# A change to a kernel

A Trainium2 kernel in raw Bass. Each change is traced through the code before it is run; then its result is given, and at the end why.

## The inputs

The reference program's inputs, by name, type and shape:

~~~text
x: float32 [4, 512, 512]
ctx_1024: float32 [4, 512, 256]
L0_xattn_in_proj_w: float32 [512, 256]
L0_xattn_conv_w: float32 [512, 4]
L0_xattn_conv_b: float32 [512]
L0_xattn_x_proj_w: float32 [48, 512]
L0_xattn_dt_proj_w: float32 [512, 16]
L0_xattn_dt_proj_b: float32 [512]
L0_xattn_A_log: float32 [512, 16]
L0_xattn_D: float32 [512]
L0_ffn_wa: float32 [512, 16]
L0_ffn_rg: float32 [16, 512, 256]
L0_ffn_rgb: float32 [16, 256]
L0_ffn_rw1: float32 [16, 512, 256]
L0_ffn_rb1: float32 [16, 256]
L0_ffn_rw2: float32 [16, 256, 512]
L0_ffn_rb2: float32 [16, 512]
L0_ffn_sg: float32 [2, 512, 256]
L0_ffn_sgb: float32 [2, 256]
L0_ffn_sw1: float32 [2, 512, 256]
L0_ffn_sb1: float32 [2, 256]
L0_ffn_sw2: float32 [2, 256, 512]
L0_ffn_sb2: float32 [2, 512]
~~~

## The kernel

This version passes the check below. Parts that the changes do not touch are left out, as marked.

~~~python
from contextlib import ExitStack
import concourse.bass as bass
from concourse import mybir
F32 = mybir.dt.float32
F32R = mybir.dt.float32r
I32 = mybir.dt.int32
U32 = mybir.dt.uint32
ALU = mybir.AluOpType
ACT = mybir.ActivationFunctionType
AX_X = mybir.AxisListType.X
P = 128
BANK = 512
B, L, D = 4, 512, 512
DM, DI, DS, DR, DC = 256, 512, 16, 16, 4
E, SH, F, TOPK = 16, 2, 256, 2
T = B * L
NT = T // P
LT = L // P
EC = DI // P
KC = D // P
MC = DM // P
FC = F // P
STEPS = B * DS
NBLK = (T * TOPK + E * (P - 1)) // P
SLOTS = 3
RING = 4
XD = DR + 2 * DS
EPS = 1e-5
def kernel_body(nc, x, ctx_t, in_proj_t, conv_w, conv_b, x_proj_t, dt_proj_t, dt_b,
                               a_log, d_skip, wa, r_up, r_b1, r_down, r_b2, s_up, s_bg, s_b1,
                               s_down, s_b2, out):
    xn_dram = nc.dram_tensor("xn_scratch", [T + P, D], F32, kind="Internal").ap()
    pair_dram = nc.dram_tensor("pair_of_slot", [NBLK * P, 2], F32, kind="Internal").ap()
    with ExitStack() as ctx:
        def sb(name, shape, dt=F32):
            return ctx.enter_context(nc.sbuf_tensor(name, shape, dt))
        def sem(name):
            return ctx.enter_context(nc.semaphore(name))
        ps = ctx.enter_context(nc.psum_tensor("ps", [P, 8, BANK], F32))
        r0 = sb("r0", [P, 10240])
        with ExitStack() as first:
            mem = first.enter_context(nc.sbuf_tensor("mem", [P, 3 * EC * T], F32))
            acc = first.enter_context(nc.sbuf_tensor("acc", [P, NT, DI], F32))
        split = sb("split", [P, 3 * EC * T])
        split_acc = sb("split_acc", [P, NT * DI])
        ru, rd, rt = (mem[:, i * EC * T:(i + 1) * EC * T] for i in range(3))
        split_u, split_d, split_t = (split[:, i * EC * T:(i + 1) * EC * T] for i in range(3))
        def view(region, start, *shape):
            n = 1
            for s in shape:
                n *= s
            v = region[:, start:start + n]
            if len(shape) == 2:
                v = v.rearrange("p (a b) -> p a b", b=shape[1])
            if len(shape) == 3:
                v = v.rearrange("p (a b c) -> p a b c", b=shape[1], c=shape[2])
            return v
        ctx_sb = view(rt, 0, MC, T)
        inp_sb = view(rt, MC * T, MC, DI)
# ... lines 60 to 68 left out
        PROJ_BANK = DT_BANK = (0, 1, 4, 5)
        TURN_BANK = (6, 7, 2, 3)
# ... lines 71 to 73 left out
        SIDE, LAST = LT - 2, LT - 1
        SUMS = (LT - 1) + (LT - 2)
        PRODS = 1 + 2
        PAIRS = STEPS // 2
        BPAIRS = DS // 2
# ... lines 79 to 81 left out
        SIDE_BANK = (4, 5, 6, 7)
        x_head, x_rest = (tuple(view(split_d, (2 * i + part) * KC * L, KC, L) for i in range(2)) for part in range(2))
        sup_raw = view(ru, SH * KC * 2 * F, SH, KC * 2 * F).rearrange("p s (k f) -> p s k f", k=KC)
        sup_head, sup_rest = (view(split_u, part * SH * KC * 2 * F, SH, KC * 2 * F).rearrange("p s (k f) -> p s k f", k=KC)
                              for part in range(2))
        sdown_raw = view(rt, SH * FC * D, SH, FC * D).rearrange("p s (c d) -> p s c d", c=FC)
        sdown_head, sdown_rest = (view(split_t, part * SH * FC * D, SH, FC * D).rearrange("p s (c d) -> p s c d", c=FC)
                                  for part in range(2))
        sy_raw = view(rt, 2 * SH * FC * D + SH * FC * L, SH * FC, L)
        sy_head, sy_rest = (view(split_t, 2 * SH * FC * D + part * SH * FC * L, SH * FC, L) for part in range(2))
        def one_pass(ap):
            return ap.bitcast(F32R)
        UP = KC * 2 * F
        up_w = view(r0, 0, SLOTS, UP)
        b1_w = view(r0, SLOTS * UP, SLOTS, 2 * F)
        xg = view(r0, 10240 - RING * D, RING, D)
        B2_AT = EC * T - E // 2 * D
        UPS_AT = B2_AT + E * D
        LATE_AT = UPS_AT + 2 * 2 * UP
        down_w = view(mem, 0, SLOTS, FC * D).rearrange("p s (c d) -> p s c d", c=FC)
        hb = view(mem, SLOTS * FC * D, 2, 2 * F)
        b2_all = view(mem, B2_AT, E, D)
        up_head, up_rest = (tuple(view(split, UPS_AT + (2 * half + part) * UP, KC, 2 * F) for half in range(2)) for part in range(2))
        xg_head, xg_rest = (view(split, LATE_AT + part * 2 * D, 2, D) for part in range(2))
        hy_head, hy_rest = (view(split, LATE_AT + 4 * D + part * 2 * F, 2, F) for part in range(2))
        hg = view(mem, LATE_AT + 4 * D + 4 * F, 2, F)
        hy = view(mem, LATE_AT + 4 * D + 6 * F, 2, F)
        dw_head, dw_rest = (view(split_acc, part * RING * FC * D, RING, FC * D) for part in range(2))
        ident = sb("ident", [P, P])
        before = sb("before", [P, P])
        ones = sb("ones", [P, P])
        xproj_sb = sb("xproj_sb", [P, EC, XD])
        dtproj_sb = sb("dtproj_sb", [DR, DI])
        convw_sb = sb("convw_sb", [P, EC, DC])
        convb_sb = sb("convb_sb", [P, EC])
        dtb_sb = sb("dtb_sb", [P, EC])
        dskip_sb = sb("dskip_sb", [P, EC])
        nega = sb("nega", [P, EC, DS])
        bc = sb("bc", [P, NT, XD])
        bcol = sb("bcol", [P, LT - 1, 2])
        wa_raw = sb("wa_raw", [P, KC, E])
        wa_rest = sb("wa_rest", [P, KC, E])
        wa_head = sb("wa_head", [P, KC, E])
        sbg_sb = sb("sbg_sb", [P, SH, FC])
        sb1_sb = sb("sb1_sb", [P, SH, FC])
# ... lines 127 to 170 left out
        blk_load = sb("blk_load", [P, NBLK], I32)
        blk_slot = sb("blk_slot", [P, NBLK], I32)
        pair_r = sb("pair_r", [NBLK, P, 2])
        ids = sb("ids", [P, NBLK], U32)
# ... lines 175 to 189 left out
        blkc_made blkm_made new_made run_made blocks_ready pair_made ids_stored ids_loaded idst_ready ids_ready
        base_stored pad_stored
        sh_ready sg_ready sy_ready syh_made syr_made suph_made supr_made sdh_made sdr_made wah_made war_made xr_made scores_ready scores_copied logits_copied so_ready so_added
        up_0 up_1 up_2 up_3 down_0 down_1 down_2 down_3 xg_0 xg_1 xg_2 xg_3 xgt_ready xgt_copied h_ready
        hb_ready hg_ready hy_ready hyt_ready hyt_copied hyr_made xgr_made uph_made upr_made_v upr_made_p dwh_made dwr_made o_ready yb_ready y_ready y_even y_odd
        """.split()
        S = {n: sem(n) for n in names}
        def tile(tensor, t):
            return tensor[:, bass.ds(t, 1)].rearrange("p o n -> p (o n)")
        def since(eng, semaphore, count):
            if not (isinstance(count, int) and count <= 0):
                eng.wait_ge(semaphore, count)
        def wait_apart(eng, semaphore, count):
            eng.wait_ge(semaphore, count)
            eng.sem_inc(S["waits_passed"], 1)
        def up_half(slot_j, which):
            return up_w[:, bass.ds(slot_j, 1), which * (UP // 2):(which + 1) * (UP // 2)].rearrange("p o (k f) -> p (o k) f", f=2 * F)
        block = ctx.enter_context(nc.Block())
        ds = bass.ds
        @block.sync
        def _(sp):
            s = S
            sp.dma_start(inp_sb, in_proj_t).then_inc(s["loaded_first"], 16)
            sp.dma_start(convw_sb[:], conv_w).then_inc(s["loaded_first"], 16)
            sp.dma_start(convb_sb[:], conv_b).then_inc(s["loaded_first"], 16)
            for b in range(B):
                sp.dma_start(ctx_sb[:, :, b * L:(b + 1) * L], ctx_t[:, :, b * L:(b + 1) * L]).then_inc(s[f"ctx_{b}"], 16)
            sp.dma_start(xproj_sb[:], x_proj_t).then_inc(s["loaded_scan"], 16)
            sp.dma_start(dtproj_sb[:], dt_proj_t).then_inc(s["loaded_scan"], 16)
            sp.dma_start(dtb_sb[:], dt_b).then_inc(s["loaded_scan"], 16)
            sp.dma_start(dskip_sb[:], d_skip).then_inc(s["loaded_scan"], 16)
            sp.dma_start(nega[:], a_log).then_inc(s["loaded_scan"], 16)
# ... lines 222 to 246 left out
            def load(weights, r_weights, loaded, j, r):
                e = sp.value_load(blk_e[0:1, ds(j, 1)], min_val=0, max_val=E - 1)
                new = sp.value_load(blk_load[0:1, ds(j, 1)], min_val=0, max_val=1)
                slot_j = sp.value_load(blk_slot[0:1, ds(j, 1)], min_val=0, max_val=SLOTS - 1)
                sp.dma_start(weights[:, ds(slot_j, 1)], r_weights[ds(e, 1)].rearrange("e p n -> p e n"), cond=new).then_inc(s[f"{loaded}_{r}"], 16)
                if loaded == "down":
                    sp.dma_start(b1_w[:, ds(slot_j, 1)], r_b1[ds(e, 1)].unsqueeze(0).to_broadcast([P, 1, 2 * F]),
                                 cond=new).then_inc(s[f"down_{r}"], 16)
            def load_up(j, r):
                if not isinstance(j, int) or j >= SLOTS:
                    wait_apart(sp, s["upr_made_v"], j - SLOTS + 1)
                    wait_apart(sp, s["upr_made_p"], j - SLOTS + 1)
                load(up_w, r_up, "up", j, r)
            def load_down(j, r):
                if not isinstance(j, int) or j >= SLOTS:
                    wait_apart(sp, s["dwr_made"], j - SLOTS + 1)
                    wait_apart(sp, s["hb_ready"], j - SLOTS + 1)
                load(down_w, r_down, "down", j, r)
            for j in range(SLOTS):
                load_up(j, j)
            sp.wait_ge(s["sh_ready"], SH * FC * (B - 1))
# ... lines 268 to 289 left out
        def _(pool):
# ... lines 291 to 319 left out
            def less_lost(b):
                pool.wait_ge(s["lost_made"], b + 1)
                pool.wait_ge(s["relu_made"], EC * (b + 1))
                d = delta[:, :, b * L:(b + 1) * L]
                pool.tensor_tensor(d, d, e_abs[:, b % 2], ALU.subtract).then_inc(s["relu_less"], 1)
            def delta_u(b):
                pool.wait_ge(s["delta_ready"], b + 1)
                pool.wait_ge(s["xd_ready"], b + 1)
                pool.wait_ge(s["dskip_made"], EC * (b + 1))
                pool.tensor_tensor(u[:, b], delta[:, :, b * L:(b + 1) * L], u[:, b], ALU.mult).then_inc(s["du_made"], 1)
            def rstd_first(b):
                pool.wait_ge(s["ln1_var"], b + 1)
                since(pool, s["gate_ready"], EC * b)
                pool.tensor_tensor(rstd[:], var_eps[:], minus_half[:], ALU.pow).then_inc(s["ln1_rstd"], 1)
# ... lines 334 to 343 left out
            def columns(b, step_pair):
                q = b * BPAIRS + step_pair
                since(pool, s["dbut_ready"], LAST * 2 * q)
                pool.tensor_copy(bcol[:], bc[:, b * LT:b * LT + LAST, ds(2 * step_pair + DR, 2)]).then_inc(s["bcol_ready"], 1)
            def turned_products(b, n, half, step_pair):
                k = b * DS + n
                if half == 0:
                    wait_apart(pool, s["bcol_ready"], b * BPAIRS + step_pair + 1)
                if not (isinstance(k, int) and k < 2):
                    wait_apart(pool, s["dbu_ready"], EC * (k - 1))
                for lt in range(LAST):
                    pool.tensor_scalar(dbu_t[:, half, lt], du_t[:, b * LT + lt], bcol[:, lt, half:half + 1],
                                       1.0, ALU.mult, ALU.mult).then_inc(s["dbut_ready"], 1)
            def add_even(b, step_pair):
                q = b * BPAIRS + step_pair
                wait_apart(pool, s["prod_made"], PRODS * q + 1)
                since(pool, s["prod_added"], PRODS * q)
                pool.tensor_tensor(acc[:, b * LT + LAST], acc[:, b * LT + LAST], prod[0], ALU.add).then_inc(s["prod_added"], 1)
            def add_odd(b, step_pair):
                q = b * BPAIRS + step_pair
                wait_apart(pool, s["prod_made"], PRODS * q + 2)
                if isinstance(step_pair, int) and step_pair == 0:
                    since(pool, s["side_added"], b)
                    pool.tensor_copy(side, prod[1]).then_inc(s["prod_added"], 1)
                else:
                    since(pool, s["prod_added"], PRODS * (q - 1) + 2)
                    pool.tensor_tensor(side, side, prod[1], ALU.add).then_inc(s["prod_added"], 1)
                wait_apart(pool, s["prod_made"], PRODS * q + 3)
                since(pool, s["prod_added"], PRODS * q + 1)
                pool.tensor_tensor(acc[:, b * LT + LAST], acc[:, b * LT + LAST], prod[2], ALU.add).then_inc(s["prod_added"], 1)
            def add_side(b):
                pool.wait_ge(s["mac_done"], SUMS * (b + 1) * BPAIRS)
                pool.wait_ge(s["prod_added"], PRODS * (b + 1) * BPAIRS)
                pool.tensor_tensor(acc[:, b * LT + SIDE], acc[:, b * LT + SIDE], side, ALU.add).then_inc(s["side_added"], 1)
# ... lines 378 to 415 left out
            def rstd_second(b):
                pool.wait_ge(s["ln2_var"], b + 1)
                pool.tensor_tensor(rstd2[:], var_eps2[:], minus_half[:], ALU.pow).then_inc(s["ln2_rstd"], 1)
            def base(b):
                for lt in range(LT):
                    t = b * LT + lt
                    pool.wait_ge(s["xn_ready"], t + 1)
                    pool.tensor_tensor(acc[:, t], acc[:, t], xn[b % 2][:, lt], ALU.add).then_inc(s["base_xn"], 1)
                    pool.wait_ge(s["base_xn"], t + 1)
                    pool.tensor_tensor(acc[:, t], acc[:, t], sb2_sb[:, 0], ALU.add).then_inc(s["base_ready"], 1)
            def rest(to, value, head, made):
                pool.tensor_tensor(one_pass(to), value, head, ALU.subtract).then_inc(s[made], 1)
            pool.wait_ge(s["wah_made"], 1)
            rest(wa_rest[:], wa_raw[:], wa_head[:], "war_made")
# ... lines 430 to 450 left out
            for k in range(TOPK):
                for t in range(NT):
                    pool.indirect_dma_start(out=pair_dram, out_offset=bass.IndirectOffsetOnAxis(slot[:, k, t:t + 1], 0),
                                            in_=pair[:, k, t, :], in_offset=None).then_inc(s["ids_stored"], 16)
            def store_base(t):
                pool.wait_ge(s["so_added"], t + 1)
                pool.dma_start(out[t * P:(t + 1) * P, :], acc[:, t]).then_inc(s["base_stored"], 16)
            for t in range(NT - LT):
                store_base(t)
            pool.wait_ge(s["ids_ready"], 1)
            pool.wait_ge(s["xn_even_stored"], 16 * NT // 2)
            pool.wait_ge(s["xn_odd_stored"], 16 * NT // 2)
            pool.wait_ge(s["pad_stored"], 16 * 2)
            def fetch(j):
                pool.indirect_dma_start(out=xg[:, j % RING], out_offset=None, in_=xn_dram,
                                        in_offset=bass.IndirectOffsetOnAxis(ids[:, j:j + 1], 0)).then_inc(
                                            s[f"xg_{j % RING}"], 16)
            def rest_of_up(j):
                slot_j = pool.value_load(blk_slot[0:1, j:j + 1], min_val=0, max_val=SLOTS - 1)
                pool.wait_ge(s["uph_made"], 2 * j + 2)
                pool.tensor_tensor(one_pass(up_rest[j % 2][:, KC // 2:KC]), up_half(slot_j, 1), up_head[j % 2][:, KC // 2:KC],
                                   ALU.subtract).then_inc(s["upr_made_p"], 1)
            for j in range(RING):
                fetch(j)
            rest_of_up(0)
            for t in range(NT - LT, NT):
                store_base(t)
            pool.wait_ge(s["ids_ready"], 2)
            pool.wait_ge(s["base_stored"], 16 * NT)
            BEHIND = 4
            for i in range(NBLK + BEHIND):
                if 0 < i < NBLK:
                    rest_of_up(i)
                if i + RING < NBLK:
                    pool.wait_ge(s["xgt_ready"], i + 1)
                    fetch(i + RING)
# ... lines 487 to 490 left out
                if j > 0:
                    pool.wait_ge(s["y_even" if j % 2 else "y_odd"], 16 * ((j + 1) // 2))
                pool.indirect_dma_start(out=out, out_offset=bass.IndirectOffsetOnAxis(ids[:, j:j + 1], 0),
                                        in_=y_sb[:, j % 2], in_offset=None, compute_op=ALU.add).then_inc(
                                            s["y_odd" if j % 2 else "y_even"], 16)
# ... lines 496 to 498 left out
        def _(act):
# ... lines 500 to 506 left out
            def last_tap(i):
                act.wait_ge(s["proj_ready"], i + 1)
                since(act, s["u_ready"], i - 3)
                act.activation(conv[:, i % 4], ps[:, PROJ_BANK[i % 4]], ACT.Identity, bias=convb_sb[:, i % EC:i % EC + 1],
                               scale=convw_sb[:, i % EC, DC - 1:DC]).then_inc(s["conv_first"], 1)
            def silu(i):
                b, ec = i // EC, i % EC
                act.wait_ge(s["conv_done"], i + 1)
                act.activation(u[:, b, ec], conv[:, i % 4], ACT.Silu).then_inc(s["u_ready"], 1)
            def copy_x_dbl(b):
                act.wait_ge(s["xd_ready"], b + 1)
                act.copy(x_dbl[0:XD, b], ps[0:XD, 2]).then_inc(s["xd_copied"], 1)
            def copy_bc(b):
                act.wait_ge(s["bc_ready"], b + 1)
                act.copy(bc[:, b * LT:(b + 1) * LT].rearrange("p t c -> p (t c)"),
                         ps[:, 3, 0:LT * XD]).then_inc(s["bc_copied"], 1)
            def copy_d_u(t):
                act.wait_ge(s["dsk_ready"], t + 1)
                act.copy(acc[:, t], ps[:, 6 + t % 2]).then_inc(s["dsk_copied"], 1)
            def copies(b, part):
                if part == 1:
                    copy_x_dbl(b)
                    copy_d_u(LT * b)
                if part == 2:
                    copy_d_u(LT * b + 1)
                    copy_bc(b)
                if part == 3:
                    copy_d_u(LT * b + 2)
                    copy_d_u(LT * b + 3)
# ... lines 536 to 543 left out
            def exponential(b):
                since(act, s["relu_less"], b - 1)
                for ec in range(EC):
                    act.wait_ge(s["dt_ready"], b * EC + ec + 1)
                    act.activation(e_abs[:, b % 2, ec], ps[:, DT_BANK[ec]], ACT.Abs,
                                   bias=dtb_sb[:, ec:ec + 1]).then_inc(s["abs_made"], 1)
                act.wait_ge(s["abs_made"], EC * (b + 1))
                act.activation(e_abs[:, b % 2], e_abs[:, b % 2], ACT.Exp, scale=-1.0).then_inc(s["exp_made"], 1)
            def logarithm(b):
                act.wait_ge(s["lost_made"], b + 1)
                act.activation(one_e[:, b % 2], one_e[:, b % 2], ACT.Ln).then_inc(s["ln_made"], 1)
            def copy_du(b):
                for lt in range(0, LT, 2):
                    t = b * LT + lt
                    act.wait_ge(s["dut_ready"], t + 1)
                    act.copy(du_t[:, t], ps[:, TURN_BANK[lt]]).then_inc(s["dut_copied_a"], 1)
            exponential(0)
            exponential(1)
# ... lines 562 to 575 left out
            def decays(k, half):
                for ec in range(EC):
                    since(act, s["state_ready"], EC * (k - 2) + ec + 1)
                    act.activation(decay[:, half, ec, 1:L], delta[:, ec, ds((k // DS) * L + 1, L - 1)], ACT.Exp,
                                   scale=nega[:, ec, ds(k % DS, 1)]).then_inc(s["decay_ready"], 1)
            def turned_product(k, half):
                t = (k // DS) * LT + LAST
                since(act, s["dbu_ready"], EC * (k - 1))
                act.activation(dbu_t[:, half, LAST], tile(du_t, t), ACT.Copy,
                               scale=tile(bc, t)[:, ds(k % DS + DR, 1)]).then_inc(s["dbut_made_a"], 1)
            def product(q, which):
                odd, lt = ((0, LAST), (1, SIDE), (1, LAST))[which]
                k = 2 * q + odd
                t = (k // DS) * LT + lt
                since(act, s["prod_added"], PRODS * (q - 1) + which + 1)
                act.wait_ge(s["st_ready"], LT * k + lt + 1)
                act.activation(prod[which], ps[:, 4 + lt], ACT.Copy,
                               scale=tile(bc, t)[:, ds(k % DS + DR + DS, 1)]).then_inc(s["prod_made"], 1)
            turned_product(0, 0)
            decays(0, 0)
# ... lines 596 to 619 left out
            def gates(b):
                act.wait_ge(s["ln1_ready"], b + 1)
                since(act, s["gt_ready"], LT * b)
                for ec in range(EC):
                    act.activation(gate[:, ec], xb[b % 2][:, ec], ACT.Silu, bias=shift[:, ec:ec + 1],
                                   scale=rstd[:, ec:ec + 1]).then_inc(s["gate_ready"], 1)
            def turn_normed(b):
                for lt in range(LT):
                    t = b * LT + lt
                    act.wait_ge(s["xnt_ready"], t + 1)
                    if b >= 2:
                        act.wait_ge(s["sh_ready"], SH * FC * (b - 1))
                        act.wait_ge(s["scores_ready"], b - 1)
                    act.copy(one_pass(x_head[b % 2][:, :, lt * P:(lt + 1) * P]), ps[:, SIDE_BANK[lt]].rearrange(
                        "p (k n) -> p k n", n=P)).then_inc(s["xnt_copied"], 1)
            def gelu(i):
                q = i % (SH * FC)
                act.wait_ge(s["sh_ready"], i + 1)
                since(act, s["sy_ready"], i - 1)
                act.activation(sg[:, i % 2], ps[:, 2 * (i % 2)], ACT.Gelu,
                               bias=sbg_sb[:, q // FC, q % FC:q % FC + 1]).then_inc(s["sg_ready"], 1)
            def hidden_heads(i):
                q = i % (SH * FC)
                act.wait_ge(s["sy_ready"], i + 1)
                act.copy(one_pass(sy_head[:, q]), sy_raw[:, q]).then_inc(s["syh_made"], 1)
            def copy_scores(b):
                act.wait_ge(s["scores_ready"], b + 1)
                if b == 1:
                    act.wait_ge(s["side_added"], B)
                since(act, s["logits_ready"], LT * (b - 1))
                act.copy(scores[b % 2], ps[0:E, SIDE_BANK[1]]).then_inc(s["scores_copied"], 1)
            def copy_logits(first, last):
                act.wait_ge(s["logits_ready"], LT * (last + 1))
                act.copy(aff[:, first * LT:(last + 1) * LT].rearrange("p t e -> p (t e)"),
                         ps[:, SIDE_BANK[0], first * LT * E:(last + 1) * LT * E]).then_inc(s["logits_copied"], 1)
            act.preload_act_table(ACT.Silu)
            act.wait_ge(s["loaded_shared"], 16 * 5)
            act.copy(one_pass(wa_head[:]), wa_raw[:]).then_inc(s["wah_made"], 1)
            product(PAIRS - 1, 0)
            act.wait_ge(s["st_ready"], LT * (STEPS - 1))
# ... lines 660 to 662 left out
            act.wait_ge(s["dbu_ready"], EC * STEPS)
            act.copy(one_pass(sup_head[:, 0]), sup_raw[:, 0]).then_inc(s["suph_made"], 1)
            act.copy(one_pass(sup_head[:, 1]), sup_raw[:, 1]).then_inc(s["suph_made"], 1)
            turn_normed(0)
            gates(1)
            act.wait_ge(s["loaded_sdown"], 16)
            act.copy(one_pass(sdown_head), sdown_raw).then_inc(s["sdh_made"], 1)
            act.wait_ge(s["prod_added"], PRODS * PAIRS)
            gelu(0)
# ... lines 672 to 709 left out
            def turn_tokens(j, half):
                act.wait_ge(s["xgt_ready"], j + 1)
                since(act, s["h_ready"], j - 1)
                act.copy(one_pass(xg_head[:, half]), ps[:, 4 + half]).then_inc(s["xgt_copied"], 1)
            def hidden_gate(j, half):
                act.wait_ge(s["hb_ready"], j + 1)
                act.activation(hg[:, half], hb[:, half, 0:F], ACT.Gelu).then_inc(s["hg_ready"], 1)
            def turn_hidden(j, half):
                act.wait_ge(s["hyt_ready"], j + 1)
                act.copy(one_pass(hy_head[:, half]), ps[:, 2 + half, 0:F]).then_inc(s["hyt_copied"], 1)
            def up_heads(j, r, round_):
                slot_j = act.value_load(blk_slot[0:1, ds(j, 1)], min_val=0, max_val=SLOTS - 1)
                if not isinstance(j, int) or j >= 2:
                    wait_apart(act, s["h_ready"], j - 1)
                wait_apart(act, s[f"up_{r}"], 16 * (round_ + 1))
                for which in range(2):
                    act.copy(one_pass(up_head[r % 2][:, which * (KC // 2):(which + 1) * (KC // 2)]), up_half(slot_j, which)).then_inc(s["uph_made"], 1)
            def down_heads(j, r, round_):
                slot_j = act.value_load(blk_slot[0:1, ds(j, 1)], min_val=0, max_val=SLOTS - 1)
                if not isinstance(j, int) or j >= RING:
                    wait_apart(act, s["o_ready"], j - RING + 1)
                wait_apart(act, s[f"down_{r}"], 2 * 16 * (round_ + 1))
                act.copy(one_pass(dw_head[:, r]), down_w[:, ds(slot_j, 1)].rearrange("p o c d -> p (o c d)")).then_inc(s["dwh_made"], 1)
            def block_result(j, half, pair):
                act.wait_ge(s["yb_ready"], j + 1)
                if not (isinstance(pair, int) and pair <= 0):
                    wait_apart(act, s["y_odd" if half else "y_even"], 16 * pair)
                act.activation(y_sb[:, half], yb[:, half], ACT.Copy, scale=row_w[:, ds(j, 1)]).then_inc(s["y_ready"], 1)
            def step(j, round_, r):
                hidden_gate(j, r % 2)
                if not isinstance(j, int) or j + 2 < NBLK:
                    up_heads(j + 2, (r + 2) % RING, round_ + (r + 2) // RING)
                if not isinstance(j, int) or j + 1 < NBLK:
                    down_heads(j + 1, (r + 1) % RING, round_ + (r + 1) // RING)
                if not isinstance(j, int) or j >= 2:
                    block_result(j - 2, r % 2, (RING // 2) * round_ + (r - 2) // 2)
                turn_hidden(j, r % 2)
                if not isinstance(j, int) or j + 3 < NBLK:
                    turn_tokens(j + 3, (r + 1) % 2)
            up_heads(0, 0, 0)
# ... lines 750 to 766 left out
        def _(dve):
# ... lines 768 to 778 left out
            def one_and_lost(b):
                e_b, one_b = e_abs[:, b % 2], one_e[:, b % 2]
                dve.wait_ge(s["exp_made"], b + 1)
                if b < 2:
                    dve.wait_ge(s["dsk_ready"], LT * (B - 2 + b + 1))
                else:
                    dve.wait_ge(s["delta_ready"], b - 1)
                dve.tensor_scalar(one_b, e_b, 1.0, None, ALU.add).then_inc(s["onep_made"], 1)
                dve.wait_ge(s["onep_made"], b + 1)
                dve.scalar_tensor_tensor(out=e_b, in0=one_b, scalar=-1.0, in1=e_b, op0=ALU.add,
                                         op1=ALU.subtract).then_inc(s["lost_made"], 1)
            def relu(b):
                for ec in range(EC):
                    dve.wait_ge(s["abs_made"], b * EC + ec + 1)
                    dve.tensor_scalar(delta[:, ec, b * L:(b + 1) * L], ps[:, DT_BANK[ec]], dtb_sb[:, ec:ec + 1], 0.0,
                                      ALU.add, ALU.max).then_inc(s["relu_made"], 1)
            def add_logarithm(b):
                d = delta[:, :, b * L:(b + 1) * L]
                dve.wait_ge(s["ln_made"], b + 1)
                dve.wait_ge(s["relu_less"], b + 1)
                dve.tensor_tensor(d, one_e[:, b % 2], d, ALU.add).then_inc(s["delta_ready"], 1)
            def delta_u(b):
                dve.wait_ge(s["delta_ready"], b + 1)
                dve.wait_ge(s["xd_ready"], b + 1)
                dve.wait_ge(s["dskip_made"], EC * (b + 1))
                dve.tensor_tensor(u[:, b], delta[:, :, b * L:(b + 1) * L], u[:, b], ALU.mult).then_inc(s["du_last"], 1)
# ... lines 805 to 817 left out
            def copy_du(b):
                for lt in range(1, LT, 2):
                    t = b * LT + lt
                    dve.wait_ge(s["dut_ready"], t + 1)
                    dve.tensor_copy(du_t[:, t], ps[:, TURN_BANK[lt]]).then_inc(s["dut_copied_v"], 1)
# ... lines 823 to 845 left out
            def scans(k, half):
                since(dve, s["st_ready"], LT * (k - 1))
                for ec in range(0, EC, 2):
                    dve.wait_ge(s["decay_ready"], EC * k + ec + 2)
                    dve.wait_ge(s["dbu_ready"], EC * k + ec + 2)
                    dve.tensor_tensor_scan(state[:, half, ec:ec + 2].rearrange("p e l -> p (e l)"),
                                           decay[:, half, ec:ec + 2].rearrange("p e l -> p (e l)"),
                                           ps[:, ec:ec + 2].rearrange("p e l -> p (e l)"), 0.0, ALU.mult,
                                           ALU.add).then_inc(s["state_ready"], 2)
            def sums(q, odd):
                k = 2 * q + odd
                first = SUMS * q + (LAST if odd else 0)
                since(dve, s["mac_done"], first)
                for lt in range(SIDE if odd else LAST):
                    t = (k // DS) * LT + lt
                    dve.wait_ge(s["st_ready"], LT * k + lt + 1)
                    dve.scalar_tensor_tensor(
                        out=tile(acc, t), in0=ps[:, 4 + lt], scalar=tile(bc, t)[:, ds(k % DS + DR + DS, 1)],
                        in1=tile(acc, t), op0=ALU.mult, op1=ALU.add).then_inc(s["mac_done"], 1)
# ... lines 865 to 891 left out
            def normed(b):
                dve.wait_ge(s["ln2_aggr"], LT * (b + 1))
                dve.tensor_scalar(var_eps2[:], meanvar2[:, :, 1], EPS, None, ALU.add).then_inc(s["ln2_var"], 1)
                dve.wait_ge(s["ln2_rstd"], b + 1)
                if b >= 2:
                    dve.wait_ge(s["xn_odd_stored" if b % 2 else "xn_even_stored"], 16 * LT * (b // 2))
                    dve.wait_ge(s["xnt_ready"], LT * (b - 1))
                    dve.wait_ge(s["base_xn"], LT * (b - 1))
                for lt in range(LT):
                    dve.tensor_scalar(xn[b % 2][:, lt], acc[:, b * LT + lt], meanvar2[:, lt, 0:1], rstd2[:, lt:lt + 1],
                                      ALU.subtract, ALU.mult).then_inc(s["xn_ready"], 1)
            def token_rests(b):
                for lt in range(LT):
                    t = b * LT + lt
                    dve.wait_ge(s["xnt_copied"], t + 1)
                    cols = slice(lt * P, (lt + 1) * P)
                    dve.tensor_tensor(one_pass(x_rest[b % 2][:, :, cols]), ps[:, SIDE_BANK[lt]].rearrange("p (k n) -> p k n", n=P),
                                      x_head[b % 2][:, :, cols], ALU.subtract).then_inc(s["xr_made"], 1)
            def hidden_rests(i):
                q = i % (SH * FC)
                dve.wait_ge(s["syh_made"], i + 1)
                dve.tensor_tensor(one_pass(sy_rest[:, q]), sy_raw[:, q], sy_head[:, q], ALU.subtract).then_inc(s["syr_made"], 1)
            def hidden_shared(i):
                q = i % (SH * FC)
                dve.wait_ge(s["sg_ready"], i + 1)
                since(dve, s["so_ready"], LT * (i // (SH * FC)))
                dve.scalar_tensor_tensor(out=sy_raw[:, q], in0=ps[:, 2 * (i % 2) + 1],
                                         scalar=sb1_sb[:, q // FC, q % FC:q % FC + 1], in1=sg[:, i % 2],
                                         op0=ALU.add, op1=ALU.mult).then_inc(s["sy_ready"], 1)
            def add_shared(b, tiles):
                for lt in tiles:
                    t = b * LT + lt
                    dve.wait_ge(s["so_ready"], t + 1)
                    dve.wait_ge(s["base_ready"], t + 1)
                    dve.tensor_tensor(acc[:, t], ps[:, 6 + lt % 2], acc[:, t], ALU.add).then_inc(s["so_added"], 1)
            def pick_experts():
# ... lines 928 to 941 left out
                dve.wait_ge(s["hot_made"], TOPK)
                dve.tensor_tensor(one_pass(member[:]), hot[:, 0], hot[:, 1], ALU.add).then_inc(s["member_made"], 1)
            def weigh_pairs():
                dve.tensor_tensor(wsum[:], top[:, :, 0], top[:, :, 1], ALU.add).then_inc(s["wsum_made"], 1)
                dve.wait_ge(s["wsum_made"], 1)
                dve.reciprocal(wsum[:], wsum[:]).then_inc(s["wsum_made"], 1)
                dve.wait_ge(s["wsum_made"], 2)
                dve.tensor_copy(pair[:, :, :, 0], tok_f[:].unsqueeze(1).to_broadcast([P, TOPK, NT])).then_inc(s["pair_made"], 1)
                for k in range(TOPK):
                    dve.tensor_tensor(pair[:, k, :, 1], top[:, :, k], wsum[:], ALU.mult).then_inc(s["weights_ready"], 1)
# ... lines 952 to 1041 left out
            list_blocks()
            hidden_rests(8)
            hidden_rests(9)
            hidden_shared(10)
            hidden_rests(10)
            hidden_shared(11)
            hidden_rests(11)
            add_shared(2, every)
            for i in range(12, 16):
                hidden_shared(i)
                hidden_rests(i)
            dve.wait_ge(s["idst_ready"], 1)
            dve.tensor_copy(ids[:], ps[:, SIDE_BANK[0], 0:NBLK]).then_inc(s["ids_ready"], 1)
            dve.tensor_copy(row_w[:], ps[:, SIDE_BANK[0], NBLK:2 * NBLK]).then_inc(s["ids_ready"], 1)
            dve.wait_ge(s["blocks_ready"], 2)
            def rest_of_up(j, half):
                slot_j = dve.value_load(blk_slot[0:1, ds(j, 1)], min_val=0, max_val=SLOTS - 1)
                dve.wait_ge(s["uph_made"], 2 * j + 1)
                dve.tensor_tensor(one_pass(up_rest[half][:, 0:KC // 2]), up_half(slot_j, 0), up_head[half][:, 0:KC // 2],
                                  ALU.subtract).then_inc(s["upr_made_v"], 1)
            rest_of_up(0, 0)
            add_shared(3, every)
            def rest_of_tokens(j, half):
                dve.wait_ge(s["xgt_copied"], j + 1)
                dve.tensor_tensor(one_pass(xg_rest[:, half]), ps[:, 4 + half], xg_head[:, half], ALU.subtract).then_inc(s["xgr_made"], 1)
            def hidden_bias(j, half):
                slot_j = dve.value_load(blk_slot[0:1, ds(j, 1)], min_val=0, max_val=SLOTS - 1)
                dve.wait_ge(s["dwh_made"], j + 1)
                dve.wait_ge(s["h_ready"], j + 1)
                dve.tensor_tensor(hb[:, half], ps[:, half], tile(b1_w, slot_j), ALU.add).then_inc(s["hb_ready"], 1)
            def hidden(j, half):
                since(dve, s["hyt_ready"], j - 1)
                dve.wait_ge(s["hg_ready"], j + 1)
                dve.wait_ge(s["hb_ready"], j + 1)
                dve.tensor_tensor(hy[:, half], hg[:, half], hb[:, half, F:2 * F], ALU.mult).then_inc(s["hy_ready"], 1)
            def add_bias(j, half):
                e = dve.value_load(blk_e[0:1, ds(j, 1)], min_val=0, max_val=E - 1)
                since(dve, s["y_ready"], j - 1)
                dve.wait_ge(s["o_ready"], j + 1)
                dve.tensor_tensor(yb[:, half], ps[:, 6 + half], tile(b2_all, e), ALU.add).then_inc(s["yb_ready"], 1)
            def rest_of_hidden(j, half):
                dve.wait_ge(s["hyt_copied"], j + 1)
                dve.tensor_tensor(one_pass(hy_rest[:, half]), ps[:, 2 + half, 0:F], hy_head[:, half], ALU.subtract).then_inc(s["hyr_made"], 1)
            def rest_of_down(j, r):
                slot_j = dve.value_load(blk_slot[0:1, ds(j, 1)], min_val=0, max_val=SLOTS - 1)
                dve.wait_ge(s["dwh_made"], j + 1)
                dve.tensor_tensor(one_pass(dw_rest[:, r]), down_w[:, ds(slot_j, 1)].rearrange("p o c d -> p (o c d)"),
                                  dw_head[:, r], ALU.subtract).then_inc(s["dwr_made"], 1)
            def step(j, r):
                hidden_bias(j, r % 2)
                if not isinstance(j, int) or j >= 1:
                    rest_of_hidden(j - 1, (r - 1) % 2)
                if not isinstance(j, int) or j + 2 < NBLK:
                    rest_of_tokens(j + 2, r % 2)
                hidden(j, r % 2)
                if not isinstance(j, int) or j >= 2:
                    add_bias(j - 2, r % 2)
                if not isinstance(j, int) or j + 2 < NBLK:
                    rest_of_up(j + 2, r % 2)
                rest_of_down(j, r)
            rest_of_tokens(0, 0)
            rest_of_tokens(1, 1)
            rest_of_up(1, 1)
            for j in range(RING):
                if j == 2:
                    dve.wait_ge(s["loaded_b2"], 16 * 2)
                step(j, j)
            with dve.Fori(1, (NBLK - 2) // RING) as jj:
                for r in range(RING):
                    step(RING * jj + r, r)
            for j in range((NBLK - 2) // RING * RING, NBLK):
                step(j, j % RING)
            rest_of_hidden(NBLK - 1, (NBLK - 1) % 2)
            for j in range(NBLK - 2, NBLK):
                add_bias(j, j % 2)
        @block.tensor
        def _(pe):
            s = S
            def project_in(b):
                pe.wait_ge(s[f"ctx_{b}"], 16)
                for ec in range(EC):
                    i = b * EC + ec
                    since(pe, s["conv_done"], i - 3)
                    for mc in range(MC):
                        mm = pe.matmul(ps[:, PROJ_BANK[i % 4]], inp_sb[:, mc, ec * P:(ec + 1) * P],
                                       ctx_sb[:, mc, b * L:(b + 1) * L], start=(mc == 0), stop=(mc == MC - 1))
                    mm.then_inc(s["proj_ready"], 1)
# ... lines 1129 to 1148 left out
            def project_dt(b):
                pe.wait_ge(s["xd_copied"], b + 1)
                for ec in range(EC):
                    since(pe, s["relu_made"], EC * (b - 1) + ec + 1)
                    pe.matmul(ps[:, DT_BANK[ec]], dtproj_sb[:, ec * P:(ec + 1) * P], x_dbl[0:DR, b],
                              start=True, stop=True).then_inc(s["dt_ready"], 1)
# ... lines 1155 to 1187 left out
            def products(k, half):
                pe.wait_ge(s["dbut_ready"], LAST * (k + 1))
                pe.wait_ge(s["dbut_made_a"], k + 1)
                for ec in range(EC):
                    since(pe, s["state_ready"], EC * (k - 1) + ec + 1)
                    for lt in range(LT):
                        mm = pe.transpose(ps[:, ec, lt * P:(lt + 1) * P], dbu_t[:, half, lt, ec * P:(ec + 1) * P], ident[:])
                    mm.then_inc(s["dbu_ready"], 1)
# ... lines 1196 to 1219 left out
            def turn_gates(b):
                pe.wait_ge(s["gate_ready"], EC * (b + 1))
                since(pe, s["xr_made"], LT * b)
                since(pe, s["logits_copied"], b - 1)
                if b == 2:
                    pe.wait_ge(s["so_added"], LT)
                for lt in range(LT):
                    for ec in range(EC):
                        mm = pe.transpose(ps[:, SIDE_BANK[lt], ec * P:(ec + 1) * P], gate[:, ec, lt * P:(lt + 1) * P], ident[:])
                    mm.then_inc(s["gt_ready"], 1)
            def turn_normed(b):
                if b in (1, 2):
                    pe.wait_ge(s["logits_copied"], b)
                if b == 3:
                    pe.wait_ge(s["scores_copied"], b)
                for lt in range(LT):
                    pe.wait_ge(s["xn_ready"], b * LT + lt + 1)
                    for kc in range(KC):
                        mm = pe.transpose(ps[:, SIDE_BANK[lt], kc * P:(kc + 1) * P], xn[b % 2][:, lt, kc * P:(kc + 1) * P], ident[:])
                    mm.then_inc(s["xnt_ready"], 1)
            def split_product(to, operands, first=True, last=True):
                n = len(operands)
                for i, (l_head, l_rest, r_head, r_rest) in enumerate(operands):
                    pe.matmul(to, one_pass(l_head), one_pass(r_head), start=(first and i == 0), stop=False)
                    pe.matmul(to, one_pass(l_head), one_pass(r_rest), start=False, stop=False)
                    mm = pe.matmul(to, one_pass(l_rest), one_pass(r_head), start=False,
                                   stop=(last and i == n - 1))
                return mm
            def logits(b):
                pe.wait_ge(s["xr_made"], LT * (b + 1))
                if b + 1 < B:
                    pe.wait_ge(s["gated"], LT * (b + 2))
                split_product(ps[0:E, SIDE_BANK[1]],
                              [(wa_head[:, kc], wa_rest[:, kc], x_head[b % 2][:, kc], x_rest[b % 2][:, kc])
                               for kc in range(KC)]).then_inc(s["scores_ready"], 1)
            def turn_logits(b):
                pe.wait_ge(s["scores_copied"], b + 1)
                if b == 2:
                    pe.wait_ge(s["xr_made"], LT * B)
                for lt in range(LT):
                    t = b * LT + lt
                    pe.transpose(ps[:, SIDE_BANK[0], t * E:(t + 1) * E], scores[b % 2][:, lt * P:(lt + 1) * P],
                                 ident[0:E, 0:E]).then_inc(s["logits_ready"], 1)
            def up_shared(i):
                b, q = i // (SH * FC), i % (SH * FC)
                e, fc = q // FC, q % FC
                since(pe, s["supr_made"], e + 1 if b == 0 else 0)
                pe.wait_ge(s["xr_made"], LT * (b + 1))
                since(pe, s["sy_ready"], i - 1)
                for part in range(2):
                    col = part * F + fc * P
                    mm = split_product(ps[:, 2 * (i % 2) + part],
                                       [(sup_head[:, e, kc, col:col + P], sup_rest[:, e, kc, col:col + P],
                                         x_head[b % 2][:, kc], x_rest[b % 2][:, kc]) for kc in range(KC)])
                mm.then_inc(s["sh_ready"], 1)
# ... lines 1275 to 1290 left out
            def count_and_rank():
                pe.wait_ge(s["member_made"], 1)
                for t in range(NT):
                    mm = pe.matmul(ps[:, SIDE_BANK[0], 0:E], one_pass(ones[:]), one_pass(member[:, t]), start=(t == 0), stop=(t == NT - 1))
                mm.then_inc(s["count_ready"], 1)
                pe.matmul(ps[:, SIDE_BANK[1], 0:NT * E], one_pass(before[:]), one_pass(member[:].rearrange("p t e -> p (t e)")), start=True, stop=False)
                for t in range(NT - 1):
                    mm = pe.matmul(ps[:, SIDE_BANK[1], (t + 1) * E:NT * E], one_pass(ones[:]),
                                   one_pass(member[:, t:t + 1]).to_broadcast([P, NT - 1 - t, E]), start=False, stop=(t == NT - 2))
                mm.then_inc(s["rank_ready"], 1)
# ... lines 1301 to 1350 left out
            pe.wait_ge(s["ids_ready"], 2)
            pe.wait_ge(s["so_added"], NT)
            def turn_tokens(j, r, round_):
                pe.wait_ge(s[f"xg_{r}"], 16 * (round_ + 1))
                since(pe, s["xgr_made"], j - 1)
                for kc in range(KC):
                    mm = pe.transpose(ps[:, 4 + r % 2, kc * P:(kc + 1) * P], xg[:, r, kc * P:(kc + 1) * P], ident[:])
                mm.then_inc(s["xgt_ready"], 1)
            def up(j, r):
                pe.wait_ge(s["xgr_made"], j + 1)
                pe.wait_ge(s["upr_made_v"], j + 1)
                pe.wait_ge(s["upr_made_p"], j + 1)
                since(pe, s["hb_ready"], j - 1)
                h = r % 2
                mm = split_product(ps[:, h], [(xg_head[:, h, kc * P:(kc + 1) * P], xg_rest[:, h, kc * P:(kc + 1) * P],
                                               up_head[h][:, kc], up_rest[h][:, kc]) for kc in range(KC)])
                mm.then_inc(s["h_ready"], 1)
            def turn_hidden(j, r):
                pe.wait_ge(s["hy_ready"], j + 1)
                since(pe, s["hyr_made"], j - 1)
                for fc in range(FC):
                    mm = pe.transpose(ps[:, 2 + r % 2, fc * P:(fc + 1) * P], hy[:, r % 2, fc * P:(fc + 1) * P], ident[:])
                mm.then_inc(s["hyt_ready"], 1)
            def down(j, r):
                pe.wait_ge(s["hyr_made"], j + 1)
                pe.wait_ge(s["dwr_made"], j + 1)
                since(pe, s["yb_ready"], j - 1)
                mm = split_product(ps[:, 6 + r % 2],
                                   [(hy_head[:, r % 2, fc * P:(fc + 1) * P], hy_rest[:, r % 2, fc * P:(fc + 1) * P],
                                     dw_head[:, r, fc * D:(fc + 1) * D], dw_rest[:, r, fc * D:(fc + 1) * D])
                                    for fc in range(FC)])
                mm.then_inc(s["o_ready"], 1)
            def step(j, round_, r):
                up(j + 1, (r + 1) % RING)
                turn_hidden(j, r)
                if not isinstance(j, int) or j + 3 < NBLK:
                    turn_tokens(j + 3, (r + 3) % RING, round_ + (r + 3) // RING)
                if not isinstance(j, int) or j >= 1:
                    down(j - 1, (r - 1) % RING)
            turn_tokens(0, 0, 0)
# ... lines 1391 to 1406 left out
def _columns(v, n):
    return v.reshape(n, P).T
def _rows(w, n):
    import numpy as np
    w = w.reshape(*w.shape[:-2], n, P, w.shape[-1])
    return np.swapaxes(w, -3, -2)
def kernel(**inputs):
    import numpy as np
# ... lines 1415 to 1441 left out
    for name, a in laid.items():
        a = np.ascontiguousarray(a)
        arrays[f"in_{name}"] = a
        args.append(nc.dram_tensor(f"in_{name}", a.shape, mybir.dt.from_np(a.dtype), kind="ExternalInput").ap())
    out = nc.dram_tensor("out", [T + P, D], F32, kind="ExternalOutput").ap()
# ... lines 1447 to 1450 left out
~~~

## The check

Each version is built for the chip and then run in the instruction-level simulator with its race detector on. The run must end, and the outputs must be finite and agree with the reference within bounds. A version can fail by a data race, a semaphore race, a deadlock, NaN or inf, wrong values, a read of memory that it has not written, or a refusal by the build. The simulator fills memory that was never written with NaN and refuses most reads of bytes that still belong to an earlier tile. The race detector takes semaphore waits and drains, with what follows from them, as order. Queue order serves between TensorE's matmuls and transposes, except in the row-tile case below; on another engine it does not order a compute instruction's write after an earlier compute instruction's read, whatever the distance. It also counts as data races, when nothing orders them, two engines on one PSUM bank and 32-partition quadrant, reads included; two matmuls from different row tiles of one tiling mode into one bank and quadrant; and two Pool instructions in which different Q7 cores both read or both write the same 16 partitions, the cores being counted from each operand's start partition. A wait on an engine's compute instruction covers its earlier compute instructions. Most reads of SBUF or PSUM bytes last written under another tensor's name are refused, padding included.

## Change 1, to the kernel above

~~~diff
--- before.py
+++ after.py
@@ -101,7 +101,8 @@
         down_w = view(mem, 0, SLOTS, FC * D).rearrange("p s (c d) -> p s c d", c=FC)
         hb = view(mem, SLOTS * FC * D, 2, 2 * F)
         b2_all = view(mem, B2_AT, E, D)
-        up_head, up_rest = (tuple(view(split, UPS_AT + (2 * half + part) * UP, KC, 2 * F) for half in range(2)) for part in range(2))
+        up_head, up_rest = (view(split, UPS_AT + part * 2 * UP, 2, UP) for part in range(2))
+        up_part = (slice(0, 4 * UP // 8), slice(4 * UP // 8, UP))
         xg_head, xg_rest = (view(split, LATE_AT + part * 2 * D, 2, D) for part in range(2))
         hy_head, hy_rest = (view(split, LATE_AT + 4 * D + part * 2 * F, 2, F) for part in range(2))
         hg = view(mem, LATE_AT + 4 * D + 4 * F, 2, F)
@@ -202,8 +203,8 @@
         def wait_apart(eng, semaphore, count):
             eng.wait_ge(semaphore, count)
             eng.sem_inc(S["waits_passed"], 1)
-        def up_half(slot_j, which):
-            return up_w[:, bass.ds(slot_j, 1), which * (UP // 2):(which + 1) * (UP // 2)].rearrange("p o (k f) -> p (o k) f", f=2 * F)
+        def up_raw(slot_j, which):
+            return up_w[:, bass.ds(slot_j, 1), up_part[which]].rearrange("p o n -> p (o n)")
         block = ctx.enter_context(nc.Block())
         ds = bass.ds
         @block.sync
@@ -468,7 +469,7 @@
             def rest_of_up(j):
                 slot_j = pool.value_load(blk_slot[0:1, j:j + 1], min_val=0, max_val=SLOTS - 1)
                 pool.wait_ge(s["uph_made"], 2 * j + 2)
-                pool.tensor_tensor(one_pass(up_rest[j % 2][:, KC // 2:KC]), up_half(slot_j, 1), up_head[j % 2][:, KC // 2:KC],
+                pool.tensor_tensor(one_pass(up_rest[:, j % 2, up_part[1]]), up_raw(slot_j, 1), up_head[:, j % 2, up_part[1]],
                                    ALU.subtract).then_inc(s["upr_made_p"], 1)
             for j in range(RING):
                 fetch(j)
@@ -723,7 +724,7 @@
                     wait_apart(act, s["h_ready"], j - 1)
                 wait_apart(act, s[f"up_{r}"], 16 * (round_ + 1))
                 for which in range(2):
-                    act.copy(one_pass(up_head[r % 2][:, which * (KC // 2):(which + 1) * (KC // 2)]), up_half(slot_j, which)).then_inc(s["uph_made"], 1)
+                    act.copy(one_pass(up_head[:, r % 2, up_part[which]]), up_raw(slot_j, which)).then_inc(s["uph_made"], 1)
             def down_heads(j, r, round_):
                 slot_j = act.value_load(blk_slot[0:1, ds(j, 1)], min_val=0, max_val=SLOTS - 1)
                 if not isinstance(j, int) or j >= RING:
@@ -1054,18 +1055,18 @@
             dve.tensor_copy(ids[:], ps[:, SIDE_BANK[0], 0:NBLK]).then_inc(s["ids_ready"], 1)
             dve.tensor_copy(row_w[:], ps[:, SIDE_BANK[0], NBLK:2 * NBLK]).then_inc(s["ids_ready"], 1)
             dve.wait_ge(s["blocks_ready"], 2)
-            def rest_of_up(j, half):
-                slot_j = dve.value_load(blk_slot[0:1, ds(j, 1)], min_val=0, max_val=SLOTS - 1)
+            def slot_of(j):
+                return dve.value_load(blk_slot[0:1, ds(j, 1)], min_val=0, max_val=SLOTS - 1)
+            def rest_of_up(j, half, slot_j):
                 dve.wait_ge(s["uph_made"], 2 * j + 1)
-                dve.tensor_tensor(one_pass(up_rest[half][:, 0:KC // 2]), up_half(slot_j, 0), up_head[half][:, 0:KC // 2],
+                dve.tensor_tensor(one_pass(up_rest[:, half, up_part[0]]), up_raw(slot_j, 0), up_head[:, half, up_part[0]],
                                   ALU.subtract).then_inc(s["upr_made_v"], 1)
-            rest_of_up(0, 0)
+            rest_of_up(0, 0, slot_of(0))
             add_shared(3, every)
             def rest_of_tokens(j, half):
                 dve.wait_ge(s["xgt_copied"], j + 1)
                 dve.tensor_tensor(one_pass(xg_rest[:, half]), ps[:, 4 + half], xg_head[:, half], ALU.subtract).then_inc(s["xgr_made"], 1)
-            def hidden_bias(j, half):
-                slot_j = dve.value_load(blk_slot[0:1, ds(j, 1)], min_val=0, max_val=SLOTS - 1)
+            def hidden_bias(j, half, slot_j):
                 dve.wait_ge(s["dwh_made"], j + 1)
                 dve.wait_ge(s["h_ready"], j + 1)
                 dve.tensor_tensor(hb[:, half], ps[:, half], tile(b1_w, slot_j), ALU.add).then_inc(s["hb_ready"], 1)
@@ -1082,13 +1083,15 @@
             def rest_of_hidden(j, half):
                 dve.wait_ge(s["hyt_copied"], j + 1)
                 dve.tensor_tensor(one_pass(hy_rest[:, half]), ps[:, 2 + half, 0:F], hy_head[:, half], ALU.subtract).then_inc(s["hyr_made"], 1)
-            def rest_of_down(j, r):
-                slot_j = dve.value_load(blk_slot[0:1, ds(j, 1)], min_val=0, max_val=SLOTS - 1)
+            def rest_of_down(j, r, slot_j):
                 dve.wait_ge(s["dwh_made"], j + 1)
                 dve.tensor_tensor(one_pass(dw_rest[:, r]), down_w[:, ds(slot_j, 1)].rearrange("p o c d -> p (o c d)"),
                                   dw_head[:, r], ALU.subtract).then_inc(s["dwr_made"], 1)
             def step(j, r):
-                hidden_bias(j, r % 2)
+                slot_j = slot_of(j)
+                if not isinstance(j, int) or j + 2 < NBLK:
+                    slot_next = slot_of(j + 2)
+                hidden_bias(j, r % 2, slot_j)
                 if not isinstance(j, int) or j >= 1:
                     rest_of_hidden(j - 1, (r - 1) % 2)
                 if not isinstance(j, int) or j + 2 < NBLK:
@@ -1097,11 +1100,11 @@
                 if not isinstance(j, int) or j >= 2:
                     add_bias(j - 2, r % 2)
                 if not isinstance(j, int) or j + 2 < NBLK:
-                    rest_of_up(j + 2, r % 2)
-                rest_of_down(j, r)
+                    rest_of_up(j + 2, r % 2, slot_next)
+                rest_of_down(j, r, slot_j)
             rest_of_tokens(0, 0)
             rest_of_tokens(1, 1)
-            rest_of_up(1, 1)
+            rest_of_up(1, 1, slot_of(1))
             for j in range(RING):
                 if j == 2:
                     dve.wait_ge(s["loaded_b2"], 16 * 2)
@@ -1363,7 +1366,8 @@
                 since(pe, s["hb_ready"], j - 1)
                 h = r % 2
                 mm = split_product(ps[:, h], [(xg_head[:, h, kc * P:(kc + 1) * P], xg_rest[:, h, kc * P:(kc + 1) * P],
-                                               up_head[h][:, kc], up_rest[h][:, kc]) for kc in range(KC)])
+                                               up_head[:, h, kc * 2 * F:(kc + 1) * 2 * F],
+                                               up_rest[:, h, kc * 2 * F:(kc + 1) * 2 * F]) for kc in range(KC)])
                 mm.then_inc(s["h_ready"], 1)
             def turn_hidden(j, r):
                 pe.wait_ge(s["hy_ready"], j + 1)
~~~

### Trace

1. The hunks, in order.
   - Views: `up_head, up_rest` go from two tuples with start `UPS_AT + (2 * half + part) * UP` to two [P, 2, UP] views with start `UPS_AT + part * 2 * UP`, inside `split`. `up_part` is new.
   - `up_half` becomes `up_raw`, a flat slice of `up_w`.
   - Pool `rest_of_up`: operands are flat views. Semaphores `uph_made` and `upr_made_p` are kept.
   - ACT `up_heads`: flat views, still two copies with `uph_made`.
   - DVE: `slot_of` is new. `rest_of_up`, `hidden_bias` and `rest_of_down` take the slot as an argument.
   - DVE `step`: loads `slot_j` and `slot_next` at its start. The calls for blocks 0 and 1 pass `slot_of(0)` and `slot_of(1)`.
   - PE `up`: the moving operands are `kc * 2 * F` column slices.

2. Shapes. `UP = KC * 2 * F` = 4 * 512 = 2048. `up_part` is slice(0, 1024) and slice(1024, 2048), the same halves as `KC // 2` chunks of 512. `up_raw` gives [P, 1024], and `up_head[:, r % 2, up_part[which]]` is [P, 1024]. On PE, kc = 3 takes columns 1536 to 2048 of one half, which is what `up_head[h][:, 3]` was. Each matmul has 512 output columns in one bank. Matmul operands are still written through `one_pass`. Shapes agree.

3. DVE slots. NBLK = (4096 + 2032) // 128 = 47. The prologue runs j = 0 to 3, the `Fori` jj = 1 to 10 gives j = 4 to 43, and the tail runs 44 to 46. Does `slot_next` read past the end? At j = 43 it reads index 45; at j = 44 it reads 46; at j = 45 and 46 the guard `j + 2 < NBLK` skips both the load and its use. Is the table ready for the earlier loads? `dve.wait_ge(s["blocks_ready"], 2)` precedes all of them. In one step two slot values and then the expert number of `add_bias` are live together; SP's `load` already holds three loaded values at once. This change of loads closes.

4. Where the new views lie in `split`. `EC * T` = 8192, `B2_AT` = 8192 - 8 * 512 = 4096, `UPS_AT` = 4096 + 16 * 512 = 12288, `LATE_AT` = 12288 + 8192 = 20480. The total is unchanged and stays below `LATE_AT`. In 2048-element pieces:
   - A 12288 to 14336, C 16384 to 18432, B 14336 to 16384, D 18432 to 20480.
   - Formerly: head of half 0 in A, rest of half 0 in B, head of half 1 in C, rest of half 1 in D.
   - Now: head of half 0 in A, head of half 1 in B, rest of half 0 in C, rest of half 1 in D.

   So B and C have changed users.

5. Who else uses those pieces? `split_d` starts at 8192, with `x_head` and `x_rest` at `(2 * i + part) * KC * L`, each 2048. `x_head[1]` is A and `x_rest[1]` is B. `split_t` starts at 16384. `sdown_head` has SH * FC * D = 2 * 2 * 512 = 2048 elements from 16384, which is C, and `sdown_rest` is D. Thus the rest of block 0's up weights now lands on the head of the shared down weights: DVE's half [0:1024) is `sdown_head[:, 0]`, and Pool's half [1024:2048) is `sdown_head[:, 1]`.

6. Are the shared down weights finished with when block 0's rest is written? The DVE order is
   `rest_of_up(0, 0, slot_of(0))`
   `add_shared(3, every)`.
   The second call waits `so_ready` up to 16, the last batch's four token tiles. The first waits only `uph_made` >= 1, behind `idst_ready` and `blocks_ready`. The body of `down_shared` is left out, but its results are bounded by the printed reader: `ps[:, 6 + lt % 2]`. Tiles 12 and 14 of batch 3 share bank 6, and tiles 13 and 15 share bank 7.

7. Could all of `down_shared(3)` have run already? Tile 14's product may not enter bank 6 before tile 12's result has been read, and that read is in `add_shared(3)`, after `rest_of_up(0, 0, ...)` on DVE. So at DVE's write at most tiles 12 and 13 are done. Could `idst_ready` come from PE after all four tiles? Then DVE would be waiting before the reads that free banks 6 and 7, so a running order excludes it. Tiles 14 and 15 still need the shared down weights after DVE has put block 0's rest over `sdown_head[:, 0]`.

8. Pool's half. Its lines are
   `pool.wait_ge(s["uph_made"], 2 * j + 2)`
   with j = 0, a wait for 2, then the subtract into C[1024:2048). Before it stand `store_base(t)` for t = 0 to 11, so `so_added` >= 12, `ids_ready` >= 1, the xn stores, the pad stores and the fetches. `store_base` for t = 12 to 15 comes after. Nothing here asks for `so_added` 13 or `so_ready` 16. In the other direction, PE waits `upr_made_p` only in `up`, and the expert part of PE starts behind `pe.wait_ge(s["so_added"], NT)`. PE's late shared products therefore are not held for Pool's write, and Pool's write is not held for them.

9. Could an unseen ACT wait cover this through `uph_made`? DVE needs `uph_made` >= 1 before `add_shared(3)`, so the first copy of `up_heads(0, 0, 0)` cannot stand behind completion of tile 14. The second copy follows in the same loop with no wait between. So `uph_made` = 2 does not imply `so_ready` 15 or 16. Pool writes `sdown_head[:, 1]` while PE reads it for tiles 14 and 15, in either order. The Trainium skill's big-picture page says engines run in parallel and synchronize only through semaphores. This is an unordered write and read of the same SBUF bytes.

10. Why the old placement closed: rest of half 0 was in B, `x_rest[1]`, last read by `up_shared(15)`. DVE had by then passed `hidden_shared(15)`, which follows `sg_ready` 16 and so `sh_ready` 16. C was first written by block 1's head, and rest of block 1 on DVE comes after `add_shared(3)`. The reordering of the two dims moves the early write from a free piece to a live one.

11. Remaining place: head of half 1 now goes to B. The `gelu` for index 15 waits `sh_ready` 16, after which `x_rest[1]` has no printed reader, and block 1's head comes after block 0's. From block 2 on, `h_ready` >= j - 1 covers head and rest of the same half under the new layout too, since each half keeps its own two pieces.

12. Weighing. The finding is one: block 0's `up_rest` overlays `sdown_head` while the last batch's shared down product still needs it. Pool against PE is unordered on every schedule, which the race detector reports when the accesses are met. DVE's overwrite, ordered before tile 14, would also spoil the values, but those are compared only at the end. Slots, shapes and semaphore counts hold. The forecast is a data race in SBUF.

Verdict before the run: it fails with a data race (chance of passing: 4 in 100).

### Result

The version failed with a data race.

~~~text
RaceCondition: Single-core race (core 0)
WRITE(split) without proper synchronization with prior op READ(split) which is PE instruction #3025, but this WRITE is only synchronized with PE instructions through #3010.
Prior Instruction I-8429 :  PE Matmult out=[dt.float32@ps_set+3584:[[4096, 128], [1, 512]]] in=[dt.float32r@split_set+16384:[[24576, 128], [1, 512]], dt.float32r@split_set+22656:[[24576, 128], [1, 128]]] start_tensor_calc=False stop_tensor_calc=False tile_size=(128, 128) tile_position=(0, 0) 
Current Instruction I-6085 : DVE TensorTensor out=[dt.float32r@split_set+16384:[[24576, 128], [1, 1024]]] in=[dt.float32@r0_set:R[DVE_tmp_6090][[10240, 128], [1, 1024]], dt.float32@split_set+12288:[[24576, 128], [1, 1024]]] op=AluOpType.subtract  update:S[upr_made_v]++1
Prior Instruction Traceback:
  File 
~~~

## Trying a fix

Steps 5 and 10 found it: `split_set+16384` is `sdown_head`, read by PE #3025 for an odd tile (`ps_set+3584`, bank 7); the DVE write there is `up_rest` of half 0, synchronized only through #3010. The repair must interleave halves and parts again.

~~~diff
--- before.py
+++ after.py
@@ -102,5 +102,5 @@
         hb = view(mem, SLOTS * FC * D, 2, 2 * F)
         b2_all = view(mem, B2_AT, E, D)
-        up_head, up_rest = (view(split, UPS_AT + part * 2 * UP, 2, UP) for part in range(2))
+        up_head, up_rest = (view(split, UPS_AT, 2, 2, UP)[:, :, part] for part in range(2))
         up_part = (slice(0, 4 * UP // 8), slice(4 * UP // 8, UP))
         xg_head, xg_rest = (view(split, LATE_AT + part * 2 * D, 2, D) for part in range(2))
~~~

The three-dimension `view` orders half, part, column, so half 0's rest returns to 14336 and half 1's head to 16384, the places of the passing kernel. The four pieces still end at 20480, and every `[:, half, columns]` use keeps its shape, with a larger step between halves. The risk is a second fault in the hoisted DVE slot loads that the race hid; their indices and guards hold, so it weighs little. Chance of passing: 93 in 100.

The patched version passed the check.

The pass confirms the cause, and the patch cures the fault: block 0's rest and the shared down weights no longer overlap, and no order was added. It gives up the part-outer layout alone; the flat halves and the early slot loads stay and ran in the same pass, though no run tested them alone. That bank 7 means an odd tile rests on the reader in `add_shared`, since the writing PE lines are left out; the stationary operand agrees, as 22656 is 128 columns into `sy_rest`, which starts at 22528. The try says that the repair must interleave, which is too strong: calling DVE's `rest_of_up` for block 0 after `add_shared(3, every)`, and making Pool's wait for `so_added` of `NT`, would also order both writes, though no run tested it. The patch puts half 1's head back on `sdown_head`, and the ACT lines that place that copy after the shared product's reads are left out; that it is ordered rests on the two passes. The patched version was not run on a chip.

## Why change 1 failed

The check's rule decides: a write needs order, from semaphore waits or drains and what follows from them, after an earlier read of the same bytes on another engine. The Trainium skill's big-picture page says the same of engines, which synchronize only through semaphores. Before the change, placement supplied the safety: block 0's rest lay on a piece whose readers DVE had already waited for. By step 7's inference a chip would be harmed too, since tiles 14 and 15 would read spoiled weights.

The trace in hindsight. The forecast of a data race was right. Steps 4 to 7 decided it: the exchanged pieces, their earlier user, and DVE's write ahead of `add_shared(3, every)`.

Step 12 is false in treating DVE's overwrite as only spoiling values. It looked for the race in Pool against PE, a pair that the run neither confirms nor refutes; the reported pair is DVE against PE, on tile 13: the stationary operand is at the second 128 columns of `sy_rest`, and DVE had already waited for tiles 0 to 11 in `add_shared(2, every)`. Step 7 had left that tile as possibly done without asking whether DVE waits for it, and the result settles that DVE's waits do not cover the read.

The patched version lacks both overlaps. That tile 14 waits for bank 6 to be read stays an inference, because the PE lines that write banks 6 and 7 for the shared experts are left out.

To carry over. When a change swaps the order of dimensions in a view over shared scratch, recompute each piece's start, and check each engine's first write to each moved piece against the order that puts it after the earlier tenant's reads and writes.
